# A change to a kernel

A Trainium2 kernel in raw Bass. Each change is traced through the code before it is run; then its result is given, and at the end why.

## The kernel

This version passes the check below. Parts that the changes do not touch are left out, as marked.

~~~python
from contextlib import ExitStack
import itertools
import numpy as np
import concourse.bass as bass
from concourse import mybir
F32 = mybir.dt.float32
BF16 = mybir.dt.bfloat16
F32R = mybir.dt.float32r
ALU = mybir.AluOpType
ACT = mybir.ActivationFunctionType
AX = mybir.AxisListType
B = 32
T_IMG, T_TXT = 64, 32
T = T_IMG + T_TXT
D = 192
HALF = D // 2
PATCH, CIN = 16, 3
KP = CIN * PATCH * PATCH
KC = KP // 128
NH, DH = 12, 16
HH = NH // 2
HPAD = 32
# ... lines 23 to 27 left out
NS = 64
F = 768
FC = F // 128
GS = 8
NGR = NS // GS
SC = 4
# ... lines 34 to 47 stand in the diff
NPAIR = 2 * B
assert NTILES >= (2 * NTOK + NE * 127) // 128 and UNIT == SC * FC * D
EPS = 1e-5
UNROLL = 4
N_CLOCK = 384
def item(eng, sem, b, per=1):
    eng.wait_ge(sem, b * per + per)
def reused(eng, sem, b, depth, per=1):
    if not isinstance(b, int) or b >= depth:
        eng.wait_ge(sem, b * per - (depth - 1) * per)
def steps(eng, n, stages, unroll=UNROLL, depth=UNROLL):
    last = max(lag for _, lag in stages)
    first = -(-(last + depth) // unroll) * unroll
    for t in range(first):
        for stage, lag in stages:
            if t >= lag:
                stage(t - lag, (t - lag) % unroll)
    end = n // unroll
    with eng.Fori(first // unroll, end) as j:
        for u in range(unroll):
            for stage, lag in stages:
                stage(j * unroll + (u - lag), (u - lag) % unroll)
    for t in range(end * unroll, n + last):
        for stage, lag in stages:
            if t - lag < n:
                stage(t - lag, (t - lag) % unroll)
def few_steps(n, stages, unroll=2):
    for t in range(n + max(lag for _, lag in stages)):
        for stage, lag in stages:
            if 0 <= t - lag < n:
                stage(t - lag, (t - lag) % unroll)
# ... lines 79 to 90 left out
def build(nc, A):
    with ExitStack() as ctx:
        g = Prog(nc)
        def sem(name):
            return ctx.enter_context(nc.semaphore(name))
        def sb(name, shape, dt=F32):
# ... lines 97 to 110 stand in the diff
        g.ring = [g.flat[:, u * UNIT:(u + 1) * UNIT] for u in range(NF)]
        g.raw = g.flat[:, (NF - 2) * UNIT:NF * UNIT]
        g.h = g.flat[0:T, NF * UNIT:].rearrange("p (b d) -> p b d", d=D)
        g.s_e, g.s_hi, g.s_lo, g.s_top, g.s_b1r = (sem(n) for n in ("s_e", "s_hi", "s_lo", "s_top", "s_b1r"))
        g.s_x = [sem(f"s_x{i}") for i in range(NX)]
        g.s_add = sem("s_add")
        g.s_ring = [sem(f"s_ring{i}") for i in range(NU)]
        psum = ctx.enter_context(nc.psum_tensor("psum", [128, 8, 512], F32))
        g.ps = psum
# ... lines 120 to 150 left out
def layernorm_scale(eng_v, eng_s, g, s):
    st = g.stats
    mean, half_diff, var, sq = (g.lnt[:, i, :] for i in range(4))
    if eng_v is not None:
        v = eng_v
        v.tensor_tensor(mean, st[:, :, 1], st[:, :, 4], ALU.add).then_inc(s, 1)
        v.tensor_tensor(half_diff, st[:, :, 1], st[:, :, 4], ALU.subtract).then_inc(s, 1)
# ... lines 158 to 164 left out
        v.reciprocal(g.rstd[:, :], sq).then_inc(s, 1)
        v.wait_ge(s, 8)
        v.scalar_tensor_tensor(g.nmr[:, :], mean, -0.5, g.rstd[:, :], ALU.mult, ALU.mult).then_inc(s, 1)
# ... lines 168 to 192 left out
    for gr in range(NGR):
# ... lines 194 to 197 left out
ORDER = use_order()
TURN = {unit: u for u, unit in enumerate(ORDER)}
def load_unit(sp, A, g, u):
    gr, part = ORDER[u]
    src = A["slot_w1"][2 * gr + part] if part < 2 else A["slot_w2"][2 * gr + part - 2]
    sp.dma_start(g.ring[u % NU], src).then_inc(g.s_ring[u % NU], 16)
# ... lines 204 to 215 left out
def embed(nc, A, g):
    NT = B * T_IMG
    CH = 512
    NCH = NT // CH
# ... lines 220 to 222 left out
    with ExitStack() as ctx:
        def sem(name):
            return g.phase_sem(name)
        def sb(name, shape, dt=F32):
            return ctx.enter_context(nc.sbuf_tensor(name, shape, dt))
# ... lines 228 to 233 left out
        ones = sb("ones_e", [128, 128])
# ... lines 235 to 237 left out
        s_ones, s_wsign, s_wabs, s_sfps, s_sf = (sem(n) for n in ("e_ones", "e_wsign", "e_wabs", "e_sfps", "e_sf"))
# ... lines 239 to 296 left out
        def _(v):
# ... lines 298 to 301 left out
            def scale_tiles(c):
                for u in range(TPC):
                    v.wait_ge(s_tile, c * TPC + u + 1)
                    for i in range(2):
                        b = c * (2 * TPC) + 2 * u + i
                        v.tensor_tensor(g.h[0:T_IMG, bass.ds(b, 1), :],
                                        g.ps[64 * i:64 * i + 64, u, 0:D].unsqueeze(1),
                                        sf[64 * i:64 * i + 64, :].unsqueeze(1), ALU.mult).then_inc(s_out, 1)
            v.wait_ge(s_txt, 16)
            with v.Fori(0, NCH) as c:
                scale_tiles(c)
                v.wait_ge(s_out, c * SPC + (SPC + 2 * TPC))
                for i in range(SPC):
                    v.bn_stats(g.stats[:, bass.ds(c * SPC + i, 1), :].rearrange("p a s -> p (a s)"),
                               g.h[:, bass.ds(c * SPC + i, 1), :].rearrange("p a d -> p (a d)")).then_inc(s_stats, 1)
            v.wait_ge(s_stats, B)
            layernorm_scale(v, None, g, s_ln)
def attention0(nc, A, g):
    with ExitStack() as ctx:
        def sem(name):
            return g.phase_sem("a_" + name)
        def sb(name, shape, dt=F32):
            return ctx.enter_context(nc.sbuf_tensor("a_" + name, shape, dt))
# ... lines 325 to 354 left out
        scores = g.ps[0:T, 3:6, 0:HG * T].rearrange("p r (h t) -> p r h t", t=T)
        bank_pT = [g.ps[0:T, 6 + r % 2, 0:HG * T] for r in range(NG)]
# ... lines 357 to 363 stand in the diff
            pool.memset(vv[:, :, :, :], 1.0).then_inc(s_vset, 1)
            pool.wait_ge(s_vset, 1)
            pool.memset(xT[HALF:HALF + 1, :, 1, :], 1.0).then_inc(s_set, 1)
            pool.wait_ge(s_w, 7 * 16)
            def norm_input(b, i):
                reused(pool, s_xTp, b, 2)
                pool.tensor_scalar(xn[:, i % 2, :].unsqueeze(1), g.h[:, bass.ds(b, 1), :], g.rstd[:, bass.ds(b, 1)],
                                   g.nmr[:, bass.ds(b, 1)], ALU.mult, ALU.add).then_inc(s_xn, 1)
            def add_bias(b, i):
                item(pool, s_xn, b)
                hb = g.h[:, bass.ds(b, 1), :]
                pool.tensor_tensor(hb, hb, bo[:, :].unsqueeze(1), ALU.add).then_inc(s_bo, 1)
            few_steps(B, [(norm_input, 0), (add_bias, 0)], UNROLL)
        @block.scalar
        def _(act):
# ... lines 379 to 384 left out
            def x_copy(b, i):
                item(act, s_xTp, b)
                reused(act, s_vp, b, 2)
                act.activation(xT[0:HALF, i % 2, :, :],
                               bank_x[0:HALF, 0:2 * T].rearrange("p (k t) -> p k t", k=2), ACT.Copy).then_inc(s_xTs, 1)
            def q_copy(b, i):
                item(act, s_qp, b)
                reused(act, s_sc, b, 2)
                act.activation(qT[:, i % 2, :, :], bank_q[:, :, :], ACT.Copy).then_inc(s_qs, 1)
# ... lines 394 to 399 left out
            def v_copy(b, i):
                item(act, s_vp, b)
                reused(act, s_oTp, b, 4)
                act.activation(vv[:, i, :, 0:DH],
                               bank_x[0:T, 2 * T:2 * T + D].rearrange("p (h d) -> p h d", d=DH), ACT.Copy).then_inc(s_vs, 1)
            def exponent(b, i):
                item(act, s_sub, b)
                act.activation(p[:, i % 2, :, :], p[:, i % 2, :, :], ACT.Exp, scale=DH ** -0.5).then_inc(s_exp, 1)
            def p_copy(b, r):
                act.wait_ge(s_pTp, b * NG + r + 1)
                reused(act, s_oTp, b, 1)
                act.activation(pT[:, r, :, :], bank_pT[r].rearrange("p (h t) -> p h t", t=T), ACT.Copy).then_inc(s_pTs, 1)
# ... lines 412 to 420 left out
        def _(v):
            def residual(b, i):
                item(v, s_op, b)
                item(v, s_bo, b)
                hb = g.h[:, bass.ds(b, 1), :]
                v.tensor_tensor(hb, bank_out.unsqueeze(1), hb, ALU.add).then_inc(s_res, 1)
# ... lines 427 to 432 left out
            def subtract(b, i):
# ... lines 434 to 465 left out
        def _(pe):
# ... lines 467 to 502 left out
            def score(b, i):
                item(pe, s_ks, b)
                reused(pe, s_sub, b, 1)
                for hf in range(2):
                    for r in range(NG):
                        rows = slice(HPAD * r, HPAD * r + HPAD)
# ... lines 509 to 537 left out
                for c in range(2):
                    mm = pe.matmul(bank_out, oT[:, c, :], wo[:, c, :], start=(c == 0), stop=(c == 1))
                mm.then_inc(s_op, 1)
# ... lines 541 to 547 stand in the diff
            return ctx.enter_context(nc.sbuf_tensor("m_" + name, shape, dt))
        g.yT = sb("yT", [128, KQ, SH, B])
        g.combT = sb("combT", [128, B, T])
        dispatch(nc, A, g)
# ... lines 552 to 561 stand in the diff
    NQ = B // CH
    with ExitStack() as ctx:
        def sem(name):
            return g.phase_sem("d_" + name)
        def sb(name, shape, dt=F32):
            return ctx.enter_context(nc.sbuf_tensor("d_" + name, shape, dt))
# ... lines 568 to 594 left out
        def wide(small, n):
            return small.unsqueeze(2).broadcast_to([small.shape[0], small.shape[1], n])
# ... lines 597 to 599 left out
        def _(v):
            v.tensor_scalar(neg_mean[:, :], g.lnt[:, 0, :], -0.5, None, ALU.mult).then_inc(s_neg, 1)
            v.tensor_tensor(t_ms[:, :], g.rstd[:, :], g.rstd[:, :], ALU.mult).then_inc(s_chain, 1)
# ... lines 603 to 615 left out
            v.wait_ge(s_bn, NP)
# ... lines 617 to 619 left out
            v.wait_ge(s_bn, NP + 3)
            v.tensor_tensor(m_a, m_a, m_b, ALU.add).then_inc(s_bn, 1)
            v.wait_ge(s_bn, NP + 4)
# ... lines 623 to 684 left out
        def _(act):
# ... lines 686 to 691 left out
            def square(q, i):
                act.wait_ge(s_u, q * 2 + 1)
                act.activation(junk[:, :].unsqueeze(1), u[:, bass.ds(q * 2, 1), :], ACT.Square,
                               accum_out=ss[:, bass.ds(q * 2, 1)]).then_inc(s_sq, 1)
                act.wait_ge(s_sq, q + 1)
            steps(act, NP, [(x_copy, 1), (square, 0)])
            act.wait_ge(s_bn, NP + 5)
# ... lines 699 to 705 left out
            def turned_copy(q, i):
                item(act, s_cTp, q)
                act.activation(g.combT[:, chunk(q), :], b_cT, ACT.Copy).then_inc(s_cTs, 1)
            def y_copy(q, i):
                item(act, s_yp, q)
                act.activation(g.yT[:, :, :, chunk(q)].rearrange("p k s b -> p b k s"), b_y,
                               ACT.Copy).then_inc(s_ys, 1)
            few_steps(NQ, [(dispatch_exp, 1), (combine_exp, 1), (turned_copy, 2), (y_copy, 3)])
        @block.tensor
        def _(pe):
# ... lines 716 to 723 left out
            def products(q, i):
# ... lines 725 to 749 left out
            def gather(q, i):
                item(pe, s_dTs, q)
                reused(pe, s_ys, q, 1)
                for b in range(CH):
                    for k in range(KQ):
                        for r in range(2):
                            mm = pe.matmul(b_y[64 * r:64 * r + 64, b, k, :], u[:, q * CH + b, 64 * k:64 * k + 64],
# ... lines 757 to 763 stand in the diff
        def sem(name):
            return g.phase_sem("f_" + name)
        def sb(name, shape, dt=F32):
            return ctx.enter_context(nc.sbuf_tensor("f_" + name, shape, dt))
# ... lines 768 to 772 left out
        y2g = sb("y2g", [128, 2, 2, D])
        b2 = sb("b2", [2 * NS, D])
        s_b2w = sem("b2w")
        s_b1, s_b2, s_h1, s_hid_a, s_hid_v, s_hTp, s_hb, s_gelu, s_y2p, s_y2s = (
            sem(n) for n in ("b1", "b2", "h1", "hid_a", "hid_v", "hTp", "hb", "gelu", "y2p", "y2s"))
        s_y2 = sem("y2")
        s_put = [sem(f"put_{i}") for i in range(2)]
# ... lines 780 to 798 stand in the diff
                if part < 2:
                    sp.wait_ge(s_h1, 2 * gr + 2)
                else:
                    sp.wait_ge(s_y2p, 2 * gr + part - 1)
# ... lines 803 to 819 stand in the diff
        def _(act):
            def evacuate(gr):
                for n in range(2):
                    act.wait_ge(s_h1, 2 * gr + n + 1)
                    if gr >= 1:
                        act.wait_ge(s_hTp, 3 * gr)
                    act.activation(hid[:, 0, n * N2:(n + 1) * N2], b_h[n][0], ACT.Copy).then_inc(s_hid_a, 1)
# ... lines 827 to 832 left out
            for gr in range(NGR):
                gelu(gr)
# ... lines 835 to 841 stand in the diff
                for n in range(2):
                    v.wait_ge(s_h1, 2 * gr + n + 1)
                    if gr >= 1:
                        v.wait_ge(s_hTp, 3 * gr)
                    v.tensor_copy(hid[:, 1, n * N2:(n + 1) * N2], b_h[n][1]).then_inc(s_hid_v, 1)
            def add_bias(gr):
# ... lines 848 to 855 left out
            def y_copy(gr):
                v.wait_ge(s_y2p, 2 * gr + 2)
                if gr >= 2:
                    v.wait_ge(s_put[gr % 2], 16 * (gr // 2))
                v.tensor_copy(y2g[:, gr % 2, :, :], g.ps[:, 7, 0:2 * D].rearrange("p (r d) -> p r d", r=2)).then_inc(s_y2s, 1)
# ... lines 861 to 868 left out
        def _(pe):
            def landed(gr, part):
                u = TURN[gr, part]
                pe.wait_ge(g.s_ring[u % NU], 16 * (u // NU + 1))
                return g.ring[u % NU]
            def first(gr):
# ... lines 875 to 878 left out
                for n in range(2):
                    for k in range(KQ):
# ... lines 881 to 887 stand in the diff
            def turn(gr):
                pe.wait_ge(s_hid_a, 2 * gr + 2)
# ... lines 890 to 914 left out
def combine(nc, A, g):
    NB = 8
    with ExitStack() as ctx:
        def sem(name):
            return g.phase_sem("c_" + name)
        s_mm, s_res, s_st, s_ln = (sem(n) for n in ("mm", "res", "st", "ln"))
        block = ctx.enter_context(nc.Block())
        @block.tensor
        def _(pe):
            for b in range(B):
                if b >= NB:
                    pe.wait_ge(s_res, b - NB + 1)
                pe.matmul(g.ps[0:T, b % NB, 0:D], g.combT[:, b, :], g.y2[:, b, :], start=True, stop=True).then_inc(s_mm, 1)
# ... lines 928 to 941 left out
def attention1(nc, A, g):
    with ExitStack() as ctx:
        def sem(name):
            return g.phase_sem("b_" + name)
        def sb(name, shape, dt=F32):
            return ctx.enter_context(nc.sbuf_tensor("b_" + name, shape, dt))
# ... lines 948 to 964 left out
        ones = sb("ones", [HALF, T])
        s_keep, s_hTp, s_hTs, s_gp, s_gs, s_ones, s_cs = (
# ... lines 967 to 1059 left out
        def _(act):
            def norm_input(b, i):
                reused(act, s_xTp, b, 2)
                act.activation(xn[:, i % 2, :], g.h[:, b, :], ACT.Identity, scale=g.rstd[:, b:b + 1],
                               bias=g.nmr[:, b:b + 1]).then_inc(s_xn, 1)
# ... lines 1065 to 1108 left out
        def _(pe):
# ... lines 1110 to 1121 left out
            def transpose_p(b, i):
                item(pe, s_exp, b)
                reused(pe, s_pTs, b, 1)
                pe.transpose(b_pT, p[:, i % 2, :], g.ident[0:T, 0:T]).then_inc(s_pTp, 1)
# ... lines 1126 to 1133 left out
            def project_v(b, i):
# ... lines 1135 to 1137 left out
                mm.then_inc(s_v, 1)
# ... lines 1139 to 1156 left out
            def gate(b, i):
                item(pe, s_hTs, b)
                if isinstance(b, int) and b == 0:
                    pe.wait_ge(s_w, 5 * 16)
                for k in range(2):
                    mm = pe.matmul(b_g, hT[:, i % 2, k, :], wr[:, k, :], start=(k == 0), stop=(k == 1))
                mm.then_inc(s_gp, 1)
            steps(pe, B, [(gate, 7), (transpose_x, 1), (project, 2), (transpose_qk, 3), (transpose_p, 4), (turn_h, 6),
                          (project_v, 2), (score, 3), (attend, 4)])
            pe.wait_ge(s_ones, 1)
            pe.wait_ge(s_gs, B)
            for k in range(2):
                mm = pe.matmul(b_cs, ones[:, :], wr[:, k, :], start=(k == 0), stop=(k == 1))
            mm.then_inc(s_cs, 1)
def route(nc, A, g):
    with ExitStack() as ctx:
        def sem(name):
            return g.phase_sem("r1_" + name)
# ... lines 1175 to 1201 stand in the diff
        b1_lo = sb("b1_lo", [128, NE * F // 128], F32R)
        s_b1, s_b1h, s_b1l = sem("b1"), sem("b1h"), sem("b1l")
        many = sb("many", [T, 128, PART], BF16)
# ... lines 1205 to 1220 stand in the diff
        def _(sp):
            sp.dma_start(A["out"][0:NTOK, :].rearrange("(b t) d -> t b d", t=T), g.h[:, :, :]).then_inc(s_h, 16)
            sp.dma_start(b1s[:, :], A["moe_b1"].rearrange("e (q f) -> (e q) f", f=NE * F // 128)).then_inc(s_b1, 16)
            sp.wait_ge(s_zero, 1)
            sp.dma_start(A["out"][NTOK:NTOK + 128, :], zero[:, 0:D]).then_inc(s_tab, 16)
            sp.dma_start(A["xtab"][NTOK:NTOK + 128, :], zero[:, :]).then_inc(s_tab, 16)
            rows = A["xtab"][0:NTOK, :].rearrange("(b t) d -> t b d", t=T)
            for q in range(4):
# ... lines 1229 to 1236 stand in the diff
            pool.memset(ones[:, :], 1.0).then_inc(s_ones, 1)
            pool.memset(zero[:, :], 0.0).then_inc(s_zero, 1)
            pool.wait_ge(s_b1h, 1)
            pool.tensor_tensor(b1_lo[:, :], b1s[:, :], b1_hi[:, :].bitcast(F32), ALU.subtract).then_inc(s_b1l, 1)
# ... lines 1241 to 1246 left out
        def _(act):
            act.wait_ge(g.s_rw, 64)
            act.activation(many[:, :, :], iota[0:T, :].unsqueeze(2).broadcast_to([T, 128, PART]), ACT.Copy).then_inc(s_many, 1)
            act.activation(number[:, :], iota[0:T, 0:B], ACT.Copy).then_inc(s_many, 1)
            act.wait_ge(s_d, 1)
            act.activation(ex[:, :], ex[:, :], ACT.Exp).then_inc(s_ex, 1)
# ... lines 1253 to 1264 stand in the diff
        def _(v):
            done = [0]
            def link(ins):
                done[0] += 1
                ins.then_inc(s_v, 1)
                v.wait_ge(s_v, done[0])
            def wide(x, n):
                return x.unsqueeze(2).broadcast_to([x.shape[0], x.shape[1], n])
            v.wait_ge(g.s_rw, 64)
            v.wait_ge(s_ones, 1)
            link(v.tensor_tensor(g.lg[:, :, :], g.lg[:, :, :], wide(g.rstd[:, :], NE), ALU.mult))
            link(v.tensor_tensor(key[:, :, :], wide(g.nmr[:, :], NE),
                                 g.colsum[:, :].unsqueeze(1).broadcast_to([T, B, NE]), ALU.mult))
            link(v.tensor_tensor(g.lg[:, :, :], g.lg[:, :, :], key[:, :, :], ALU.add))
            experts = iota[0:T, 0:NE].unsqueeze(1).broadcast_to([T, B, NE])
            for k in range(2):
                src = g.lg if k == 0 else lg2
# ... lines 1282 to 1290 stand in the diff
            v.wait_ge(s_ex, 1)
# ... lines 1292 to 1302 stand in the diff
                                      cnt[:, :, :].rearrange("p e b -> p (e b)"), 0.0, ALU.mult, ALU.add))
            upto_, n_, tiles, ctiles, shift = (e8[:, i, :] for i in range(5))
            start = e8[:, 5, :]
            link(v.tensor_copy(upto_, cum[:, :, B - 1]))
            link(v.memset(start, 0.0))
            link(v.tensor_copy(e8[:, 5, 1:NE], e8[:, 0, 0:NE - 1]))
            link(v.tensor_tensor(n_, upto_, start, ALU.subtract))
            link(v.tensor_scalar(tiles, n_, 1.0 / 128, 127.0 / 128 - 0.5 + 1.0 / 256, ALU.mult, ALU.add))
            link(v.tensor_scalar(tiles, tiles, MAGIC, None, ALU.add))
            link(v.tensor_scalar(tiles, tiles, -MAGIC, None, ALU.add))
# ... lines 1313 to 1323 stand in the diff
            link(v.tensor_scalar(tile[:, :, :], tile[:, :, :], -MAGIC, None, ALU.add))
            link(v.scalar_tensor_tensor(row[:, :, :], tile[:, :, :], -128.0, place[:, :, :], ALU.mult, ALU.add))
            link(v.tensor_copy(tile_b[:, :, :], tile[:, :, :]))
            v.wait_ge(s_many, 2)
            def along(x, n):
                return x.unsqueeze(1).broadcast_to([T, n, PART])
            for q in range(NP):
                i, k = q % 2, q * PART // B
                cols = slice(PART * q % B, PART * q % B + PART)
                if q >= 2:
                    v.wait_ge(s_part, q - 1)
                v.tensor_tensor(occ[:, i, :, :], many[:, 0:NTILES, :], along(tile_b[:, k, cols], NTILES),
                                ALU.is_equal).then_inc(s_occ, 1)
                v.tensor_tensor(ohp[:, i, :, :], many[:, :, :], along(row[:, k, cols], 128), ALU.is_equal).then_inc(s_ohp, 1)
# ... lines 1338 to 1365 stand in the diff
                    mm = pe.matmul(b_list, ohp[:, q % 2, :, j], info[:, q % 2, :, :, j], start=(q == 0 and j == 0),
                                   stop=(q == NP - 1 and j == PART - 1))
                mm.then_inc(s_list if q == NP - 1 else s_part, 1)
def expert_tiles(nc, A, g):
    with ExitStack() as ctx:
        def sem(name):
            return g.phase_sem("x_" + name)
        def sb(name, shape, dt=F32):
            return ctx.enter_context(nc.sbuf_tensor("x_" + name, shape, dt))
        N2 = F // 2
        xg = sb("xg", [128, NX, DX])
# ... lines 1377 to 1379 left out
        hid = sb("hid", [128, F])
        h_hi = sb("h_hi", [128, FC, 128], F32R)
# ... lines 1382 to 1387 stand in the diff
        s_x, s_add = g.s_x, g.s_add
        b_x = g.ps[:, 0, 0:256].rearrange("p (k t) -> p k t", k=2)
        b_h = [g.ps[:, 1 + n, 0:N2] for n in range(2)]
# ... lines 1391 to 1397 left out
        def _(sp):
            sp.dma_start(b2[:, :, :], A["moe_b2"].unsqueeze(0).broadcast_to([128, NE, D])).then_inc(s_b2, 16)
        @block.gpsimd
        def _(pool):
# ... lines 1402 to 1404 left out
            pool.wait_ge(s_one, 1)
            for t in range(NTILES + 4):
# ... lines 1407 to 1412 stand in the diff
                if t == NX - 1:
                    for n in on_pool:
                        pool.wait_ge(g.s_hi, n_early + n + 1)
                        _, full, hi, lo = g.late_pieces[n]
                        pool.tensor_tensor(lo, full, hi.bitcast(F32), ALU.subtract).then_inc(g.s_lo, 1)
                i = t - 4
                if i >= 0:
                    pool.wait_ge(s_ys, i + 1)
                    if i >= 1:
                        pool.wait_ge(s_add, 16 * i)
                    pool.indirect_dma_start(out=A["out"][:, :],
                                            out_offset=bass.IndirectOffsetOnAxis(ap=g.idx[:, i:i + 1], axis=0),
                                            in_=ys[:, i % 2, :], in_offset=None, compute_op=ALU.add).then_inc(s_add, 16)
            pool.wait_ge(s_add, 16 * NTILES)
        @block.scalar
        def _(act):
            def x_copy(i, u):
                item(act, s_xTp, i)
                reused(act, s_h1, i, 1, 2)
                act.activation(x_hi[:, :, :], b_x, ACT.Copy).then_inc(s_xh, 1)
            def relu(i, u):
                reused(act, s_hTp, i, 1, 2)
                act.wait_ge(s_h1, i * 2 + 1)
                act.activation(hid[:, 0:N2], b_h[0], ACT.Relu).then_inc(s_r0, 1)
            def turn_copy(i, u):
                reused(act, s_y, i, 1)
                for n in range(2):
                    act.wait_ge(s_hTp, i * 2 + n + 1)
# ... lines 1441 to 1448 stand in the diff
            for n in on_vector:
                v.wait_ge(g.s_hi, n_early + n + 1)
                _, full, hi, lo = g.late_pieces[n]
                v.tensor_tensor(lo, full, hi.bitcast(F32), ALU.subtract).then_inc(s_lo_v, 1)
            v.wait_ge(s_b2, 16)
            def x_rest(i, u):
                item(v, s_xh, i)
# ... lines 1456 to 1461 stand in the diff
                v.tensor_scalar(hid[:, N2:F], b_h[1], 0.0, None, ALU.max).then_inc(s_r1, 1)
            def turn_rest(i, u):
                for n in range(2):
                    v.wait_ge(s_hh, i * 2 + n + 1)
                    v.tensor_tensor(h_lo[:, 3 * n:3 * n + 3, :], b_hT[n], h_hi[:, 3 * n:3 * n + 3, :].bitcast(F32),
                                    ALU.subtract).then_inc(s_hl, 1)
            def add_bias(i, u):
                e = v.value_load(g.te[0:1, bass.ds(i, 1)], min_val=0, max_val=NE - 1)
                item(v, s_y, i)
                if not isinstance(i, int) or i >= 2:
                    v.wait_ge(s_add, i * 16 - 16)
                v.tensor_tensor(ys[:, u % 2, :].unsqueeze(1), b_y[u % 2][:, 0, :].unsqueeze(1), b2[:, bass.ds(e, 1), :],
# ... lines 1474 to 1480 stand in the diff
            pe.wait_ge(g.s_lo, n_early)
            pe.wait_ge(g.s_b1r, 32)
            regs = [pe.alloc_register(f"tile_expert{u}") for u in range(UNROLL)]
            def pick(i, u):
                pe.reg_load(regs[u], g.te[0:1, bass.ds(i, 1)])
# ... lines 1486 to 1489 left out
            def transpose_x(i, u):
                if isinstance(i, int):
                    pe.wait_ge(s_x[u], 16 * (i // NX + 1))
                else:
                    pe.wait_ge(s_x[u], (i - u) * (16 // NX) + 16)
# ... lines 1495 to 1498 left out
            def first(i, u):
# ... lines 1500 to 1503 left out
                for n in range(2):
# ... lines 1505 to 1507 left out
                    mm.then_inc(s_h1, 1)
# ... lines 1509 to 1531 left out
def lay_out(i):
# ... lines 1533 to 1540 left out
    q = {
# ... lines 1542 to 1544 left out
        "tok_move": np.tile(a["L0_tok_move_bias"], KP // CIN).reshape(KC, 128).T,
        "tok_keep": (kw != 0).astype(np.float32).reshape(KC, 128).T,
        "ident": np.eye(128, dtype=np.float32),
        "head_mask": np.kron(np.ones((HH // 2, 1)), np.kron(np.eye(2), np.ones((DH, 1)))).astype(np.float32),
        "a0_wqk": np.concatenate([np.concatenate([a["L0_attn_Wq"], a["L0_attn_Wk"]], 1),
                                  np.concatenate([a["L0_attn_bq"], a["L0_attn_bk"]])[None]], 0),
# ... lines 1551 to 1558 stand in the diff
    q["slot_w2"] = w2.transpose(1, 0, 4, 2, 3, 5).reshape(2 * NGR, 128, UNIT)
    q["slot_b1"] = a["L0_ffn_fc1_bias"].reshape(2, NGR, SC, FC, 128).transpose(4, 1, 0, 3, 2).reshape(128, NS * FC)
    theta = np.float32(10000.0) ** (-2.0 * np.arange(D // 2, dtype=np.float32) / np.float32(D))
    angle = np.arange(T, dtype=np.float32)[:, None] * theta[None, :].astype(np.float32)
    cos, sin = np.cos(angle).astype(np.float32), np.sin(angle).astype(np.float32)
    q["rope_cos"] = np.tile(np.repeat(cos, 2, axis=1), (1, 2))
# ... lines 1565 to 1572 left out
    q["iota"] = np.tile(np.arange(128, dtype=np.float32), (128, 1))
# ... lines 1574 to 1584 left out
def declare(nc, arrays):
    A = {k: nc.dram_tensor(f"in_{k}", v.shape, mybir.dt.from_np(v.dtype), kind="ExternalInput").ap()
         for k, v in arrays.items()}
    A["out"] = nc.dram_tensor("out_h", (NTOK + 128, D), F32, kind="ExternalOutput").ap()
    A["ytab"] = nc.dram_tensor("ytab", (NS, B, D), F32, kind="Internal").ap()
    A["xtab"] = nc.dram_tensor("xtab", (NTOK + 128, DX), F32, kind="Internal").ap()
# ... lines 1591 to 1599 left out
~~~

## The check

Each version is built for the chip and then run in the instruction-level simulator with its race detector on. The run must end, and the outputs must be finite and agree with the reference within bounds. A version can fail by a data race, a semaphore race, a deadlock, NaN or inf, wrong values, a read of memory that it has not written, or a refusal by the build. The simulator fills memory that was never written with NaN and refuses most reads of bytes that still belong to an earlier tile. The race detector takes semaphore waits and drains, with what follows from them, as order. Queue order serves between TensorE's matmuls and transposes, except in the row-tile case below; on another engine it does not order a compute instruction's write after an earlier compute instruction's read, whatever the distance. It also counts as data races, when nothing orders them, two engines on one PSUM bank and 32-partition quadrant, reads included; two matmuls from different row tiles of one tiling mode into one bank and quadrant; and two Pool instructions in which different Q7 cores both read or both write the same 16 partitions, the cores being counted from each operand's start partition. A wait on an engine's compute instruction covers its earlier compute instructions. Most reads of SBUF or PSUM bytes last written under another tensor's name are refused, padding included.

## Change 1, to the kernel above

~~~diff
--- before.py
+++ after.py
@@ -34,14 +34,16 @@
 SH = NS // 2
 KQ = D // 64
 UNIT = 2 * KQ * F
-NU = 6
+NEARLY = 6
+NU = NEARLY + 1
 PER = 4
 NE = 8
 NW1, NW2K = NE * F, NE * D
 NW2 = FC * NW2K
 NW = 2 * NW1 + NW2
 PIECE = F
-DX = 4 * 64
+DK = 4 * 64
+DX = DK + 3
 NTILES = 55
 NTOK = B * T
 NX = 4
@@ -97,14 +99,14 @@
             return ctx.enter_context(nc.sbuf_tensor(name, shape, dt))
         g.ident = sb("ident", [128, 128])
         g.idx = sb("idx", [128, NTILES], mybir.dt.uint32)
-        g.cw = sb("cw", [128, NTILES])
+        g.tef = sb("tef", [128, NTILES])
         g.te = sb("te", [128, NTILES], mybir.dt.int32)
         g.s_const = sem("s_const")
         g.stats = sb("stats", [T, B, 6])
         g.rstd = sb("rstd", [T, B])
         g.nmr = sb("nmr", [T, B])
         g.lnt = sb("lnt", [T, 4, B])
-        NF = NU - 1
+        NF = NEARLY - 1
         assert NW + NW2K == NF * UNIT and 4 * NW2K == B * D
         held = ExitStack()
         g.flat = held.enter_context(nc.sbuf_tensor("flat", [128, NF * UNIT + B * D], F32))
@@ -357,7 +359,7 @@
         block = ctx.enter_context(nc.Block())
         @block.sync
         def _(sp):
-            for u in range(NU):
+            for u in range(NEARLY):
                 load_unit(sp, A, g, u)
         @block.gpsimd
         def _(pool):
@@ -541,7 +543,7 @@
             steps(pe, B, [(values, 4), (score, 2), (transpose_x, 0), (turn_first, 3), (output, 4), (project_q, 1), (turn_last, 3),
                           (project_kv, 1)])
             pe.wait_ge(s_sub, B)
-            keep_clock(pe, g, 6)
+            keep_clock(pe, g, 3)
 def soft_moe(nc, A, g):
     with ExitStack() as ctx:
         def sb(name, shape, dt=F32):
@@ -552,10 +554,10 @@
         g.y2 = sb("y2", [128, B, D])
         slot_ffn(nc, A, g)
         combine(nc, A, g)
-def keep_clock(pe, g, n):
+def keep_clock(pe, g, n, cols=N_CLOCK):
     pe.wait_ge(g.s_ring[0], 16)
     for _ in range(n):
-        pe.matmul(g.ps[:, 3, 0:N_CLOCK], g.ident[:, :], g.ring[0][:, 0:N_CLOCK], start=True, stop=True)
+        pe.matmul(g.ps[:, 3, 0:cols], g.ident[:, :], g.ring[0][:, 0:cols], start=True, stop=True)
 def dispatch(nc, A, g):
     NP = B // 2
     CH = 4
@@ -757,7 +759,11 @@
                                            dT[:, i, b, SH * r:SH * (r + 1)], start=True, stop=True,
                                            tile_position=(0, 64 * r))
                 mm.then_inc(s_yp, 1)
-            few_steps(NP, [(transpose_x, 0), (products, 1)])
+            def fill(q, i):
+                if q < CH:
+                    keep_clock(pe, g, 1, N_CLOCK // 2)
+            keep_clock(pe, g, 4)
+            few_steps(NP, [(transpose_x, 0), (fill, 0), (products, 1)])
             few_steps(NQ, [(transpose_logits, 0), (transpose_weights, 2), (gather, 3)])
 def slot_ffn(nc, A, g):
     with ExitStack() as ctx:
@@ -780,19 +786,21 @@
         b_h = [[g.ps[:, 2 * n + r, 0:N2] for r in range(2)] for n in range(2)]
         b_hT = [g.ps[:, 4 + q, :] for q in range(3)]
         b_y = [g.ps[:, 7, r * D:(r + 1) * D] for r in range(2)]
+        g.ring.append(g.y2[:, :, :].rearrange("p b d -> p (b d)")[:, 0:UNIT])
+        assert ORDER[NU * (NGR * PER // NU) - 1] == (NGR - 1, 1)
         block = ctx.enter_context(nc.Block())
         def put_last(eng, r):
             eng.wait_ge(s_y2s, NGR)
-            s0 = SH * r + SC * (NGR - 1)
-            eng.dma_start(g.y2[s0:s0 + SC, :, :], y2g[:, (NGR - 1) % 2, r, :]).then_inc(s_y2, 16)
+            eng.dma_start(g.y2[SH * r + NGR - 1:SH * (r + 1):NGR, :, :], y2g[:, (NGR - 1) % 2, r, :]).then_inc(s_y2, 16)
         @block.sync
         def _(sp):
             sp.dma_start(b1[:, :, :, :], A["slot_b1"].rearrange("p (g k c) -> p g k c", g=NGR, k=NCK)).then_inc(s_b1, 16)
+            load_unit(sp, A, g, NEARLY)
             sp.dma_start(b2[NS:2 * NS, :], A["fc2_b"]).then_inc(s_b2, 16)
-            by_group = A["ytab"].rearrange("(r s) b d -> s b r d", r=2)
+            by_group = A["ytab"].rearrange("(g r c) b d -> g c b r d", g=NGR, r=2)
             def put(gr):
                 sp.wait_ge(s_y2s, gr + 1)
-                sp.dma_start(by_group[SC * gr:SC * gr + SC].rearrange("c b r d -> (c b) r d"),
+                sp.dma_start(by_group[gr].rearrange("c b r d -> (c b) r d"),
                              y2g[:, gr % 2, :, :]).then_inc(s_put[gr % 2], 16)
             for u in range(NU, NGR * PER):
                 gr, part = ORDER[u - NU]
@@ -803,17 +811,20 @@
                 load_unit(sp, A, g, u)
                 if part == PER - 1:
                     put(gr)
-            put(NGR - 2)
-            sp.wait_ge(s_put[0], 16 * NGR // 2)
-            sp.wait_ge(s_put[1], 16 * (NGR // 2 - 1))
-            for r in range(2):
-                rows = slice(SH * r, SH * r + SC * (NGR - 1))
-                sp.dma_start(g.y2[rows, :, :], A["ytab"][rows, :, :]).then_inc(s_y2, 16)
+            put(NGR - 3)
+            sp.wait_ge(s_h1, 2 * NGR)
+            for gr in range(NGR - 1):
+                if gr == NGR - 3:
+                    put(NGR - 2)
+                sp.wait_ge(s_put[gr % 2], 16 * (gr // 2 + 1))
+                sp.dma_start(g.y2[gr:NS:NGR, :, :].rearrange("s b d -> s (b d)"),
+                             A["ytab"][GS * gr:GS * gr + GS, :, :].rearrange("s b d -> s (b d)")).then_inc(s_y2, 16)
             put_last(sp, 0)
-            sp.wait_ge(s_y2, 4 * 16)
+            sp.wait_ge(s_y2, (NGR + 1) * 16)
         @block.gpsimd
         def _(pool):
             pool.wait_ge(s_b2, 16)
+            pool.wait_ge(s_h1, 2 * NGR)
             pool.tensor_copy(g.y2[NS:2 * NS, :, :], b2[NS:2 * NS, :].unsqueeze(1).broadcast_to([NS, B, D])).then_inc(s_b2w, 1)
             pool.wait_ge(s_b2w, 1)
         @block.scalar
@@ -835,7 +846,7 @@
                 if gr + 1 < NGR:
                     evacuate(gr + 1)
             put_last(act, 1)
-            act.wait_ge(s_y2, 4 * 16)
+            act.wait_ge(s_y2, (NGR + 1) * 16)
         @block.vector
         def _(v):
             def evacuate(gr):
@@ -881,7 +892,7 @@
                         for c in range(SC):
                             for r in range(2):
                                 rows = slice(64 * r, 64 * r + 64)
-                                mm = pe.matmul(b_h[n][r][B * c:B * (c + 1), :], g.yT[rows, k, SC * gr + c, :],
+                                mm = pe.matmul(b_h[n][r][B * c:B * (c + 1), :], g.yT[rows, k, NGR * c + gr, :],
                                                w1[c // 2][rows, c % 2, k, n * N2:(n + 1) * N2],
                                                start=(k == 0), stop=(k == KQ - 1), tile_position=(64 * r, B * c))
                     mm.then_inc(s_h1, 1)
@@ -1175,27 +1186,26 @@
         def sb(name, shape, dt=F32):
             return ctx.enter_context(nc.sbuf_tensor("r1_" + name, shape, dt))
         iota, padrow, before, tokid = g.iota, g.padrow, g.before, g.tokid
-        ones = sb("ones", [T, 256])
+        ones = sb("ones", [128, 256])
         key = sb("key", [T, B, NE])
         oh = sb("oh", [T, 2, B, NE])
         both = sb("both", [T, B, NE])
         m = sb("m", [T, 2, B])
         ex = sb("ex", [T, B])
         c = sb("c", [T, 2, B])
-        cnt = sb("cnt", [T, NE, B])
-        cum = sb("cum", [T, NE, B])
-        lg2 = cum[:, :, :].rearrange("p e b -> p (e b)").rearrange("p (b e) -> p b e", e=NE)
-        pos = cum
-        e8 = sb("e8", [T, 6, NE])
+        cnt = sb("cnt", [128, NE, B])
+        cum = sb("cum", [128, NE, B])
+        lg2 = cum[0:T, :, :].rearrange("p e b -> p (e b)").rearrange("p (b e) -> p b e", e=NE)
+        pos = cum[0:T, :, :]
+        e8 = sb("e8", [128, 6, NE])
         place = sb("place", [T, 2, B])
         tile = sb("tile", [T, 2, B])
         row = sb("row", [T, 2, B], BF16)
         tile_b = sb("tile_b", [T, 2, B], BF16)
-        rest = sb("rest", [T, 2, B])
-        c_part = sb("c_part", [T, 3, 2, B], BF16)
         number = sb("number", [T, B], BF16)
+        gates = sb("gates", [T, B, 3])
         NP = 8
-        NCH = 5
+        NCH = 2
         PART = NPAIR // NP
         b1s = sb("b1s", [128, NE * F // 128])
         b1_hi = sb("b1_hi", [128, NE * F // 128], F32R)
@@ -1205,16 +1215,15 @@
         ohp = sb("ohp", [T, 2, 128, PART], BF16)
         occ = sb("occ", [T, 2, NTILES, PART], BF16)
         info = sb("info", [T, 2, NCH, NTILES, PART], BF16)
-        tge = sb("tge", [T, NTILES, NE])
-        tef = sb("tef", [T, NTILES])
+        tge = sb("tge", [128, NTILES, NE])
         lst = sb("lst", [128, 3, NTILES])
         zero = sb("zero", [128, DX])
         s_h, s_zero, s_norm, s_tab = (sem(n) for n in ("h", "zero", "norm", "tab"))
-        s_ones, s_v, s_d, s_ex, s_both, s_pre, s_occ, s_many, s_ohp, s_part, s_list = (
-            sem(n) for n in ("ones", "v", "d", "ex", "both", "pre", "occ", "many", "ohp", "part", "list"))
+        s_ones, s_v, s_d, s_ex, s_both, s_pre, s_occ, s_many, s_ohp, s_part, s_list, s_gates = (
+            sem(n) for n in ("ones", "v", "d", "ex", "both", "pre", "occ", "many", "ohp", "part", "list", "gates"))
         MAGIC = 1.5 * 2 ** 23
         b_intra = g.ps[0:T, 0, 0:256].rearrange("p (e b) -> p e b", e=NE)
-        b_cnt = g.ps[0:T, 1, 0:256].rearrange("p (e b) -> p e b", e=NE)
+        b_cnt = g.ps[:, 1, 0:256].rearrange("p (e b) -> p e b", e=NE)
         b_list = g.ps[:, 2, 0:NCH * NTILES].rearrange("p (c n) -> p c n", c=NCH)
         block = ctx.enter_context(nc.Block())
         @block.sync
@@ -1229,8 +1238,11 @@
                 sp.wait_ge(s_norm, (q + 1) * B // 4)
                 part = slice(q * B // 4, (q + 1) * B // 4)
                 sp.dma_start(rows[:, part, 0:D], g.h[:, part, :]).then_inc(s_tab, 16)
-                sp.dma_start(rows[:, part, D:DX], g.h[:, part, 2 * 64:D]).then_inc(s_tab, 16)
-            sp.wait_ge(s_tab, 10 * 16)
+                sp.dma_start(rows[:, part, D:DK], g.h[:, part, 2 * 64:D]).then_inc(s_tab, 16)
+                if q == 0:
+                    sp.wait_ge(s_gates, 3)
+                    sp.dma_start(rows[:, :, DK:DK + 3], gates[:, :, :]).then_inc(s_tab, 16)
+            sp.wait_ge(s_tab, 11 * 16)
             sp.wait_ge(g.s_b1r, 32)
         @block.gpsimd
         def _(pool):
@@ -1253,12 +1265,10 @@
             act.wait_ge(s_b1, 16)
             act.activation(b1_hi[:, :], b1s[:, :], ACT.Copy).then_inc(s_b1h, 1)
             act.wait_ge(s_h, 16)
-            with act.Fori(0, B // UNROLL) as j:
-                for i in range(UNROLL):
-                    hb = g.h[:, bass.ds(j * UNROLL + i, 1), :]
-                    act.activation(hb, hb, ACT.Identity, scale=g.rstd[:, bass.ds(j * UNROLL + i, 1)],
-                                   bias=g.nmr[:, bass.ds(j * UNROLL + i, 1)]).then_inc(s_norm, 1)
-            act.wait_ge(s_tab, 10 * 16)
+            for b in range(B):
+                act.activation(g.h[:, b, :], g.h[:, b, :], ACT.Identity, scale=g.rstd[:, b:b + 1],
+                               bias=g.nmr[:, b:b + 1]).then_inc(s_norm, 1)
+            act.wait_ge(s_tab, 11 * 16)
             for _, full, hi, _ in g.late_pieces:
                 act.activation(hi, full, ACT.Copy).then_inc(g.s_hi, 1)
         @block.vector
@@ -1282,9 +1292,12 @@
                 link(v.tensor_reduce(m[:, k, :], src[:, :, :], AX.X, ALU.max))
                 link(v.tensor_tensor(key[:, :, :], src[:, :, :], wide(m[:, k, :], NE), ALU.is_equal))
                 link(v.scalar_tensor_tensor(key[:, :, :], key[:, :, :], -float(NE), experts, ALU.mult, ALU.add))
+                if k == 1:
+                    v.wait_ge(s_gates, 1)
                 link(v.tensor_reduce(place[:, 0, :], key[:, :, :], AX.X, ALU.min))
                 link(v.tensor_tensor(oh[:, k, :, :], key[:, :, :], wide(place[:, 0, :], NE), ALU.is_equal))
                 if k == 0:
+                    v.tensor_scalar(gates[:, :, 2], place[:, 0, :], float(NE), None, ALU.add).then_inc(s_gates, 1)
                     link(v.scalar_tensor_tensor(lg2[:, :, :], oh[:, 0, :, :], -1e30, g.lg[:, :, :], ALU.mult, ALU.add))
             v.tensor_tensor(ex[:, :], m[:, 1, :], m[:, 0, :], ALU.subtract).then_inc(s_d, 1)
             v.tensor_tensor(both[:, :, :], oh[:, 0, :, :], oh[:, 1, :, :], ALU.add).then_inc(s_both, 1)
@@ -1292,11 +1305,8 @@
             link(v.tensor_scalar(c[:, 1, :], ex[:, :], 1.0, None, ALU.add))
             link(v.reciprocal(c[:, 0, :], c[:, 1, :]))
             link(v.tensor_tensor(c[:, 1, :], ex[:, :], c[:, 0, :], ALU.mult))
-            link(v.tensor_copy(c_part[:, 0, :, :], c[:, :, :]))
-            link(v.tensor_tensor(rest[:, :, :], c[:, :, :], c_part[:, 0, :, :], ALU.subtract))
-            link(v.tensor_copy(c_part[:, 1, :, :], rest[:, :, :]))
-            link(v.tensor_tensor(rest[:, :, :], rest[:, :, :], c_part[:, 1, :, :], ALU.subtract))
-            link(v.tensor_copy(c_part[:, 2, :, :], rest[:, :, :]))
+            v.tensor_copy(gates[:, :, 0], c[:, 1, :]).then_inc(s_gates, 1)
+            v.tensor_tensor(gates[:, :, 1], c[:, 0, :], c[:, 1, :], ALU.subtract).then_inc(s_gates, 1)
             v.wait_ge(s_pre, 1)
             link(v.tensor_copy(cnt[:, :, :], b_cnt))
             link(v.tensor_tensor_scan(cum[:, :, :].rearrange("p e b -> p (e b)"), ones[:, :],
@@ -1313,11 +1323,11 @@
             link(v.tensor_tensor_scan(ctiles, ones[:, 0:NE], tiles, 0.0, ALU.mult, ALU.add))
             link(v.tensor_tensor(shift, ctiles, tiles, ALU.subtract))
             link(v.scalar_tensor_tensor(shift, shift, 128.0, start, ALU.mult, ALU.subtract))
-            link(v.tensor_tensor(pos[:, :, :], cum[:, :, :], cnt[:, :, :], ALU.subtract))
-            link(v.tensor_tensor(pos[:, :, :], b_intra, pos[:, :, :], ALU.add))
-            link(v.tensor_tensor(pos[:, :, :], pos[:, :, :], wide(shift, B), ALU.add))
+            link(v.tensor_tensor(pos, pos, cnt[0:T, :, :], ALU.subtract))
+            link(v.tensor_tensor(pos, b_intra, pos, ALU.add))
+            link(v.tensor_tensor(pos, pos, wide(shift[0:T, :], B), ALU.add))
             for k in range(2):
-                link(v.tensor_tensor(key[:, :, :], pos[:, :, :].rearrange("p e b -> p b e"), oh[:, k, :, :], ALU.mult))
+                link(v.tensor_tensor(key[:, :, :], pos.rearrange("p e b -> p b e"), oh[:, k, :, :], ALU.mult))
                 link(v.tensor_reduce(place[:, k, :], key[:, :, :], AX.X, ALU.add))
             link(v.tensor_scalar(tile[:, :, :], place[:, :, :], 1.0 / 128, -0.5 + 1.0 / 256, ALU.mult, ALU.add))
             link(v.tensor_scalar(tile[:, :, :], tile[:, :, :], MAGIC, None, ALU.add))
@@ -1338,28 +1348,23 @@
                 v.wait_ge(s_occ, q + 1)
                 v.tensor_scalar(info[:, i, 0, :, :], occ[:, i, :, :], tokid[:, 0:1], None, ALU.mult).then_inc(s_ohp, 1)
                 v.tensor_tensor(info[:, i, 1, :, :], occ[:, i, :, :], along(number[:, cols], NTILES), ALU.mult).then_inc(s_ohp, 1)
-                for n in range(3):
-                    v.tensor_tensor(info[:, i, 2 + n, :, :], occ[:, i, :, :], along(c_part[:, n, k, cols], NTILES),
-                                    ALU.mult).then_inc(s_ohp, 1)
-            link(v.tensor_tensor(tge[:, :, :], wide(iota[0:T, 0:NTILES], NE),
-                                 ctiles.unsqueeze(1).broadcast_to([T, NTILES, NE]), ALU.is_ge))
-            link(v.tensor_reduce(tef[:, :], tge[:, :, :], AX.X, ALU.add))
-            link(v.tensor_scalar(g.te[0:T, :], tef[:, :], float(NE - 1), None, ALU.min))
+            link(v.tensor_tensor(tge[:, :, :], wide(iota[:, 0:NTILES], NE),
+                                 ctiles.unsqueeze(1).broadcast_to([128, NTILES, NE]), ALU.is_ge))
+            link(v.tensor_reduce(g.tef[:, :], tge[:, :, :], AX.X, ALU.add))
+            link(v.tensor_scalar(g.tef[:, :], g.tef[:, :], float(NE - 1), None, ALU.min))
+            link(v.tensor_copy(g.te[:, :], g.tef[:, :]))
             v.wait_ge(s_list, 1)
             link(v.tensor_copy(lst[:, 0, :], b_list[:, 0, :]))
             link(v.tensor_scalar(lst[:, 1, :], lst[:, 0, :], 1.0, None, ALU.min))
             link(v.scalar_tensor_tensor(lst[:, 2, :], b_list[:, 1, :], float(T), lst[:, 0, :], ALU.mult, ALU.add))
             link(v.scalar_tensor_tensor(lst[:, 2, :], lst[:, 1, :], padrow[:, 1:2], lst[:, 2, :], ALU.mult, ALU.add))
             link(v.tensor_scalar(g.idx[:, :], lst[:, 2, :], padrow[:, 0:1], None, ALU.add))
-            link(v.tensor_copy(g.cw[:, :], b_list[:, 2, :]))
-            link(v.tensor_tensor(g.cw[:, :], b_list[:, 3, :], g.cw[:, :], ALU.add))
-            link(v.tensor_tensor(g.cw[:, :], b_list[:, 4, :], g.cw[:, :], ALU.add))
         @block.tensor
         def _(pe):
             pe.wait_ge(s_both, 1)
             flat = both[:, :, :].rearrange("p b e -> p e b")
             pe.matmul(b_intra, before[:, :], flat, start=True, stop=True)
-            pe.matmul(b_cnt, ones[:, 0:T], flat, start=True, stop=True).then_inc(s_pre, 1)
+            pe.matmul(b_cnt, ones[0:T, 0:128], flat, start=True, stop=True).then_inc(s_pre, 1)
             for q in range(NP):
                 pe.wait_ge(s_ohp, (NCH + 1) * (q + 1))
                 for j in range(PART):
@@ -1382,6 +1387,9 @@
         h_lo = sb("h_lo", [128, FC, 128], F32R)
         b2 = sb("b2", [128, NE, D])
         ys = sb("ys", [128, 2, D])
+        mine = sb("mine", [128, UNROLL])
+        cw = sb("cw", [128, UNROLL])
+        s_mine, s_cw = sem("mine"), sem("cw")
         (s_b2, s_mem, s_one, s_lo_v, s_sum, s_xTp, s_xh, s_xl, s_h1, s_r0, s_r1, s_hTp, s_hh, s_hl, s_y, s_ya, s_ys) = (
             sem(n) for n in ("b2", "mem", "one", "lo_v", "sum", "xTp", "xh", "xl", "h1", "r0", "r1", "hTp", "hh", "hl", "y", "ya",
                              "ys"))
@@ -1407,6 +1415,7 @@
                 if t < NTILES:
                     if t >= NX:
                         pool.wait_ge(s_xTp, t - NX + 1)
+                        pool.wait_ge(s_cw, t - NX + 1)
                     pool.indirect_dma_start(out=xg[:, t % NX, :], out_offset=None, in_=A["xtab"][:, :],
                                             in_offset=bass.IndirectOffsetOnAxis(ap=g.idx[:, t:t + 1], axis=0)
                                             ).then_inc(s_x[t % NX], 16)
@@ -1441,8 +1450,8 @@
                     act.activation(h_hi[:, 3 * n:3 * n + 3, :], b_hT[n], ACT.Copy).then_inc(s_hh, 1)
             def weigh(i, u):
                 item(act, s_ya, i)
-                act.activation(ys[:, u % 2, :], ys[:, u % 2, :], ACT.Copy,
-                               scale=g.cw[:, bass.ds(i, 1)]).then_inc(s_ys, 1)
+                item(act, s_cw, i)
+                act.activation(ys[:, u % 2, :], ys[:, u % 2, :], ACT.Copy, scale=cw[:, u:u + 1]).then_inc(s_ys, 1)
             steps(act, NTILES, [(relu, 1), (x_copy, 0), (turn_copy, 1), (weigh, 2)])
         @block.vector
         def _(v):
@@ -1456,6 +1465,13 @@
                 v.tensor_tensor(x_lo[:, 0, :], b_x[:, 0, :], x_hi[:, 0, :].bitcast(F32), ALU.subtract)
                 v.tensor_tensor(x_lo[0:64, 1, :], b_x[0:64, 1, :], x_hi[0:64, 1, :].bitcast(F32),
                                 ALU.subtract).then_inc(s_xl, 1)
+            def gate(i, u):
+                item(v, s_xh, i)
+                v.tensor_tensor(mine[:, u:u + 1], xg[:, u, DK + 2:DK + 3], g.tef[:, bass.ds(i, 1)], ALU.is_equal).then_inc(s_mine, 1)
+                item(v, s_mine, i)
+                reused(v, s_ys, i, UNROLL)
+                v.scalar_tensor_tensor(cw[:, u:u + 1], xg[:, u, DK + 1:DK + 2], mine[:, u:u + 1], xg[:, u, DK:DK + 1],
+                                       ALU.mult, ALU.add).then_inc(s_cw, 1)
             def relu(i, u):
                 reused(v, s_hTp, i, 1, 2)
                 v.wait_ge(s_h1, i * 2 + 2)
@@ -1474,7 +1490,7 @@
                                 ALU.add).then_inc(s_sum, 1)
                 item(v, s_sum, i)
                 v.tensor_tensor(ys[:, u % 2, :], b_y[u % 2][:, 1, :], ys[:, u % 2, :], ALU.add).then_inc(s_ya, 1)
-            steps(v, NTILES, [(relu, 1), (x_rest, 0), (turn_rest, 1), (add_bias, 2)])
+            steps(v, NTILES, [(relu, 1), (x_rest, 0), (turn_rest, 1), (add_bias, 2), (gate, 0)])
         @block.tensor
         def _(pe):
             pe.wait_ge(s_one, 1)
@@ -1551,8 +1567,9 @@
         "a0_wv": np.concatenate([a["L0_attn_Wv"], a["L0_attn_bv"][None]], 0),
         "a0_bo": a["L0_attn_bo"],
     }
-    q.update({"norm_w": a["L0_ffn_norm_weight"], "slots": a["L0_ffn_slots"], "slot_scale": a["L0_ffn_scale"],
-              "fc2_b": a["L0_ffn_fc2_bias"]})
+    by_place = np.arange(NS).reshape(2, NGR, SC).transpose(0, 2, 1).reshape(NS)
+    q.update({"norm_w": a["L0_ffn_norm_weight"], "slots": a["L0_ffn_slots"][by_place],
+              "slot_scale": a["L0_ffn_scale"][by_place], "fc2_b": a["L0_ffn_fc2_bias"][by_place]})
     w1 = a["L0_ffn_fc1_weight"].reshape(2, NGR, 2, 2, KQ, 64, F)
     q["slot_w1"] = w1.transpose(1, 2, 0, 5, 3, 4, 6).reshape(2 * NGR, 128, UNIT)
     w2 = a["L0_ffn_fc2_weight"].reshape(2, NGR, SC, FC, 128, D)
~~~

### Trace

1. Hunks in order.
 - Constants: NEARLY = 6, NU = 7, DK = 256, DX = 259.
 - Global buffers: `g.cw` becomes `g.tef`, same shape; NF stays 5.
 - attention0: early loads are units 0..5; `keep_clock` goes from 6 to 3.
 - `keep_clock` gains `cols`.
 - dispatch: four `keep_clock` matmuls and a `fill` stage on bank 3.
 - slot_ffn: seventh ring slot inside `g.y2`, new slot order in ytab, y2 and yT, new waits, s_y2 total 9*16.
 - route: 128-partition counting, `gates`, s_gates, NCH = 2, s_tab total 11*16, norm loop unrolled, `g.tef`.
 - expert_tiles: `mine`, `cw`, s_mine, s_cw, a `gate` stage, a Pool wait.
 - lay_out: slots, scale and fc2 bias permuted by `by_place`.

2. Ring slot 6: size and owner. UNIT = 2*3*768 = 4608 floats; y2 has 32*192 = 6144 per partition, so the view fits. It is a view of y2 itself, so the tensor name matches for reader and writer. The flat ring has 5 entries and the passing kernel used six; the sixth is set in lines left out, and the append then makes index 6. `load_unit(sp, A, g, NEARLY)` fills it before any `landed` reads unit 6.

3. Is slot 6 dead before y2 gets its results? Slot 6 carries units 6, 13, 20, 27. The assert pins ORDER[27] = (7,1), a first-layer part, finished when s_h1 = 16. SP waits `s_h1, 2 * NGR` before its y2 loads, and Pool waits the same before writing rows 64..127. `put_last` on ACT waits s_y2s >= 8, which follows s_y2p = 16, issued by TensorE after those matmuls. TensorE itself had waited s_ring[6] >= 64 for unit 27, so its load is ordered too.

4. Refill waits. u = 7 waits for ORDER[0], u = 31 for ORDER[24]. `use_order` is left out. The natural order (first pair of gr+1, then second pair of gr) puts (7,1) at 27, as the assert demands, and (gr,3) at 5+4gr: 5, 9, 13, 17, 21, 25. The loop then performs puts 0..4, and `put(NGR - 3)` does 5. put(6) follows at gr = 5 in the final loop. Each group is stored once.

5. Could SP deadlock here? y_copy(6) needs put(4) and y_copy(7) needs put(5); both precede SP's s_h1 wait or need nothing after it. first(7) needs only loads 26 and 27, issued earlier. put(6) waits s_y2s = 7. gr = 5 waits s_put[1] >= 48 (puts 1, 3, 5); gr = 6 waits s_put[0] >= 64 (puts 0, 2, 4, 6). On one parity, put(gr+2) follows y_copy(gr+2), which waited for put(gr), so no mixed count arises. s_y2 receives 7 + 2 = 9 increments of 16, as both waits ask.

6. Slot permutation. `by_place` makes place 32r+8c+g hold original slot 32r+4g+c. yT is read at `NGR * c + gr` within half r: equal. ytab row 8g+4r+c is reread as k = 4r+c into partition g+8k = 32r+8c+g: equal. `put_last` writes rows 32r+7, +15, +23, +31, four rows for c = 0..3. Bias rows use the same places. The slot biases and weights stay in group order, which the unchanged loops use. The shapes of slots and scale are not printed; indexing axis 0 needs 64 entries.

7. Strided partitions: `g.y2[gr:NS:NGR, ...]` steps 8 partitions in dim 0 of a DMA. The Trainium skill's DMA page takes the partition from dim 0 and warns about later dims stepping partitions; here only dim 0 does.

8. dispatch fill. Four `keep_clock` matmuls, then one of 192 columns for q = 0..3, all into bank 3. s_ring[0] is 16 by then and its next load is in slot_ffn. Does another dispatch tensor occupy bank 3? The bank lines are left out, so this stays open: a reader on another engine that nothing orders would collide.

9. route counting. `ones[0:T, 0:128]` as stationary gives 128 output rows over K = 96; cnt, cum and e8 all have 128 rows. pos, lg2 and shift are cut to 0:T where they meet 96-row operands. iota's array has 128 rows; `tge` reads all of them under the s_rw wait.

10. gates. place at k = 0 is e-8, so +8 gives the top expert. The k = 1 reduce that overwrites place waits s_gates >= 1, so the unlinked read is closed. gates 0 and 1 read linked values of c, never rewritten. SP waits 3 before the DMA. Is there a cycle? s_norm >= 8 and s_gates need ACT's exp, Vector, Pool's memset of `ones` and SP's earlier DMAs, none of which waits on SP's later copies.

11. s_tab: 2 zero stores + 8 + 1 = 11. ACT overwrites late pieces only after 11*16. s_ohp: one ohp and two info instructions per q = NCH+1 = 3. Zero rows are DX wide, so padding entries get weight 0.

12. Weight value: (c0-c1)*mine + c1 is c0 for the top expert and c1 otherwise. That agrees with the old per-choice weights.

13. gate hazards. Tile 0: s_xh >= 1 follows the transpose, which follows s_x[0] = 16, so xg's three extra columns have landed. `item(v, s_mine, i)` orders the read of mine. Tile 4 rewrites mine[:,0]; does anything order it after tile 0's read? The Pool gather for 4 waits s_cw >= 1, the TensorE transpose waits on that gather, ACT's copy gives s_xh = 5, which Vector waits for. Closed. cw[:,0] waits s_ys >= 1, ACT's read. Tile 54: u = 2, wait s_ys >= 51, correct.

14. xg reuse: gather t waits both s_xTp and s_cw at t-3, so the new reader is covered. Deadlock: gate(t) needs weigh(t-4), done in ACT step t-2, whose cw comes from Vector step t-4 and ya from step t-2. Pool's gather t needs cw(t-4), and add_bias(i) needs only the add of i-2. The stages move on. Lines 1495-1498, which slice xg for the transpose, are not printed; a slice written through DX would be affected, with no evidence that it is.

15. Space: route loses three info planes (3*2*55*8 bf16) and gains little; expert_tiles gains under a few hundred bytes. No total can be formed.

16. Weighing: no printed line fails. The riskiest new access is `mine` and `cw` reuse, closed by `pool.wait_ge(s_cw, t - NX + 1)` and `reused(v, s_ys, i, UNROLL)`. The residue is bank 3 in dispatch, unseen. Forecast: it passes; failing that, a data race in dispatch.

Verdict before the run: it passes the check (chance of passing: 75 in 100).

### Result

The version passed the check. It also gave the right result on a Trainium2 chip.

## Why change 1 passed

A near version produced NaN or inf:

~~~text
NonfiniteError: xtab has 128 nan elements, 0.38461538461538464% of the runs that the gather moves
~~~

From that version to this one:

~~~diff
--- before.py
+++ after.py
@@ -44,5 +44,5 @@
 PIECE = F
 DK = 4 * 64
-DX = DK + 4
+DX = DK + 3
 NTILES = 55
 NTOK = B * T
~~~

The place most easily broken is the wider `xtab` row. The Pool gather moves whole rows of DX floats into `xg`, so every column of every gathered row must have been written first.

In this version three stores cover a token row: `rows[:, part, 0:D]` gives columns 0..191, `rows[:, part, D:DK]` gives 192..255, and `rows[:, :, DK:DK + 3]` gives 256..258. That is 259 columns, and `DX = DK + 3` is 259. The 128 padding rows are stored DX wide from `zero`. `sp.wait_ge(s_tab, 11 * 16)` holds the block until all eleven stores have landed.

The near version sets `DX = DK + 4`, or 260, while the gates store still ends at DK + 3, so column 259 of each token row stays unwritten. One in 260 is 0.3846%, the message's percentage; 128 NaN in 128 × 260 = 33280 elements is one per row of one gathered tile. The message names xtab and the gather; that the tile is the first is likely, not stated.

The deciding rule comes from the check's statement: memory never written holds NaN. No printed Vector line uses column 259, so harm on a chip looks unlikely; no chip run of the near version is shown.

The trace in hindsight. The forecast was right. Recounting bears out 27 for (7,1), nine s_y2 increments, eleven s_tab stores, s_ys 51 for tile 54 and three s_ohp increments per part. Nothing in the trace adds up the columns of a token row: step 11 counts the stores and says "Zero rows are DX wide", and step 14 follows reuse of `xg`, so the fill that the near version breaks went unchecked. Step 4 rests on the left-out `use_order`, step 8 on left-out bank lines, and step 14 leaves the transpose slice open. The pass settles for the simulator the open doubt about bank 3 in dispatch, and that the transpose slice does no harm.

To carry over. When a change widens a DRAM row that a gather moves whole, add up the columns that every store fills, for ordinary and padding rows alike, and compare the sum with the row width.
